# A change to a kernel

A Trainium2 kernel in raw Bass. Each change is traced through the code before it is run; then its result is given, and at the end why.

## The inputs

From the reference program:

~~~python
kernel_name = 'mk_decoder_preln_d1_seqx_r2_4d5424'
~~~

The reference program's inputs, by name, type and shape:

~~~text
x: float32 [4, 1024, 512]
ctx_1024: float32 [4, 64, 512]
L0_attn_W_qkv: float32 [512, 3072]
L0_attn_W_out: float32 [1024, 512]
L0_xattn_Wq: float32 [512, 512]
L0_xattn_Wk: float32 [512, 512]
L0_xattn_Wv: float32 [512, 512]
L0_xattn_Wo: float32 [512, 512]
L0_xattn_bo: float32 [512]
L0_xattn_Wbeta: float32 [16, 512]
L0_xattn_bbeta: float32 [16]
L0_xattn_Walpha: float32 [16, 512]
L0_xattn_balpha: float32 [16]
L0_xattn_gq: float32 [32]
L0_xattn_bq: float32 [32]
L0_xattn_gk: float32 [32]
L0_xattn_bk: float32 [32]
L0_ffn_router_w: float32 [512, 8]
L0_ffn_router_b: float32 [8]
L0_ffn_we_gate: float32 [8, 512, 512]
L0_ffn_we_up: float32 [8, 512, 512]
L0_ffn_we_down: float32 [8, 512, 512]
~~~

## The kernel

This version passes the check below. Parts that the changes do not touch are left out, as marked.

~~~python
from contextlib import ExitStack
import concourse.bass as bass
from concourse import mybir
import numpy as np
F32 = mybir.dt.float32
F32R = mybir.dt.float32r
BF16 = mybir.dt.bfloat16
I32 = mybir.dt.int32
U32 = mybir.dt.uint32
ALU = mybir.AluOpType
ACT = mybir.ActivationFunctionType
AXX = mybir.AxisListType.X
P = 128
B, T, D = 4, 1024, 512
TOK = B * T
NT = TOK // P
ET = D // P
H, HD = 16, 64
SCALE = HD ** -0.5
assert SCALE == 0.125
GH = 4
G = H // GH
QT = T // P
GW = 3 * GH * HD
WCOLS = ET * GW
XH, XD = 16, 32
TC = 64
CT = B * TC // P
NE = 8
BLK = 256
REG = TOK + BLK
NBLK = (2 * TOK) // BLK + NE - 1
NTAB = NBLK + 3
EPS = 1e-5
EPS_NORM = 1e-12
HW = D + 4
C_TOK, C_TOP, C_GAP = D, D + 1, D + 2
CREDIT = 2
MASKED = -1e30
def program(nc, io):
    dram = {}
    def scratch(name, shape, dt):
        dram[name] = nc.dram_tensor("scr_" + name, shape, dt).ap()
        return dram[name]
    scratch("xnT", (B, D, T), F32)
    scratch("kc", (B * TC, D), F32)
    scratch("vc", (B * TC, D), F32)
# ... lines 48 to 75 stand in the diff
        self.nc, self.name, self.ctx, self.sems = nc, name, ExitStack(), []
# ... lines 77 to 83 left out
    def sb(self, name, shape, dt=F32):
        return self.ctx.enter_context(self.nc.sbuf_tensor(self.name + name, shape, dt))
    def ps(self, name, shape, dt=F32):
        return self.ctx.enter_context(self.nc.psum_tensor(self.name + name, shape, dt))
    def sem(self, name):
        self.sems.append(self.nc.alloc_semaphore(self.name + name))
        return self.sems[-1]
def wait_alone(eng, sem, value, counter):
    eng.wait_ge(sem, value)
    eng.sem_inc(counter, 1)
class Chain:
    def __init__(self, eng, sem, base=0, counter=None):
        self.eng, self.sem, self.base, self.n, self.counter = eng, sem, base, 0, counter
    def do(self, ins):
        ins.then_inc(self.sem, 1)
        self.n += 1
        return self.n
# ... lines 101 to 108 left out
def context_phase(nc, io, dram, scan, early):
    with Room(nc, "c_") as rm:
        xT, wq, wv = early["xT"], early["wq"], early["wv"]
        xt = rm.sb("xt", [P, QT, D])
        xn = rm.sb("xn", [P, 2, D])
        raw = rm.sb("raw", [P, 2, T])
# ... lines 115 to 127 left out
        ident = rm.sb("ident", [P, P])
# ... lines 129 to 141 left out
        s_any = rm.sem("any")
# ... lines 143 to 145 left out
        s_whi = rm.sem("whi")
# ... lines 147 to 155 left out
        s_id = rm.sem("id")
# ... lines 157 to 274 left out
        def _(dve):
# ... lines 276 to 311 left out
            for c in range(CT):
# ... lines 313 to 333 left out
                dve.tensor_tensor(heads(kn[:, c, :]), heads(kx[:, :]), per_head(st[:, 5, :]),
                                  ALU.mult).then_inc(s_kn, 1)
                dve.wait_ge(s_kn, c + 1)
            for c in range(CT):
                dve.wait_ge(s_g2, c + 1)
                ch.step(dve.tensor_scalar(gt2[:, c, :], gt2[:, c, :], 1.0, None, ALU.add))
                dve.reciprocal(gt[:, c, :], gt2[:, c, :]).then_inc(s_g3, 1)
# ... lines 341 to 351 stand in the diff
        mv = rm.sb("mv", [P, 2])
        nw = rm.sb("nw", [P, 5])
        rot = rm.sb("rot", [P, 4, T], F32R)
        qs = rm.sb("qs", [P, 2, T], F32R)
        kh = rm.sb("kh", [P, 2, T], F32R)
        kl = rm.sb("kl", [P, 2, T], F32R)
        v2 = rm.sb("v2", [P, 2, QT, GH, 2, HD], F32R)
# ... lines 359 to 363 left out
        rT = rm.sb("rT", [P, P])
        nmax = rm.sb("nmax", [P, GH * QT])
        ident = rm.sb("ident", [P, P])
# ... lines 367 to 371 left out
        S = [rm.ps(f"S{i}", [P, T // (1 + i)]) for i in range(2)]
# ... lines 373 to 378 left out
        s_sc = rm.sem("sc")
# ... lines 380 to 382 left out
        s_wlow = rm.sem("wlow")
        s_xlow = rm.sem("xlow")
        s_zfull = rm.sem("zfull")
        s_zfree = rm.sem("zfree")
        s_rm = rm.sem("rm")
        s_radd = rm.sem("radd")
        s_rhi = rm.sem("rhi")
        s_rot = rm.sem("rot")
# ... lines 391 to 399 left out
        s_otmp = rm.sem("otmp")
# ... lines 401 to 406 stand in the diff
        s_mv = rm.sem("mv")
# ... lines 408 to 412 left out
        NG = B * G
        U = NG * GH * QT
        GU = GH * QT
# ... lines 416 to 421 left out
        def tile_of(u):
            return ORDER[u % QT]
# ... lines 424 to 473 left out
        zi = {c: z for z, c in enumerate(zorder)}
# ... lines 475 to 493 left out
        wcount, xcount = {}, {}
# ... lines 495 to 510 left out
        def _(sp):
# ... lines 512 to 527 left out
            def store(k):
# ... lines 529 to 532 left out
                sp.dma_start(dram["attT"][t:t + 2, o * HD:(o + 1) * HD, f * P:(f + 1) * P]
                             .rearrange("a d t -> d a t"),
# ... lines 535 to 543 stand in the diff
                sp.dma_start(xt[:, m % 2, :, :].rearrange("p e t -> p (e t)"), io["x"][T + m * P:T + (m + 1) * P, :]).then_inc(s_x[m % 2], 16)
# ... lines 545 to 551 left out
            for half in range(2):
                for b in range(B):
                    p0 = half * B * XH + b * XH
                    dst = slice(p0, p0 + XH)
# ... lines 556 to 563 left out
            for u in range(U + 6):
# ... lines 565 to 571 left out
                    fetch_tile(tile_in(u, 0))
# ... lines 573 to 579 stand in the diff
                sp.wait_ge(s_xst[i], 16 * QT * (B - 1))
        @block.gpsimd
        def _(gp):
# ... lines 583 to 588 left out
            def load(k):
                p = pieces[k]
                if k >= 2:
                    q = pieces[k - 2]
                    if q[0] == "x":
                        gp.wait_ge(s_xlow, xcount[q])
                    else:
                        gp.wait_ge(s_wlow, wcount[q])
                if p[0] == "x":
                    for i in range(2):
                        gp.wait_ge(s_xst[i], 16 * QT * p[1])
                    src = dram["xnT"][p[1], p[2] * P:(p[2] + 1) * P, :]
                elif p[0] == "wq":
                    src = io["wqk"][pair_of(p[1])]
                else:
                    src = io["wv"][p[1] % G]
                gp.dma_start(raw[:, k % 2, :], src).then_inc(s_load[k % 2], 16)
# ... lines 606 to 616 left out
            gp.affine_select(out=identb[:, :], in_=identb[:, :], compare_op=ALU.not_equal, fill=1.0,
                             base=0, pattern=[[-1, P]], channel_multiplier=1).then_inc(s_pool, 1)
            gp.affine_select(out=maskb[:, :], in_=maskb[:, :], compare_op=ALU.is_ge, fill=MASKED,
                             base=0, pattern=[[-1, P]], channel_multiplier=1).then_inc(s_pool, 1)
# ... lines 621 to 632 left out
            def norm_tile(m):
# ... lines 634 to 640 left out
                gp.tensor_scalar(xt[:, m % 2, :, :], xt[:, m % 2, :, :], mv[:, 0:1], nw[:, 3:4], ALU.subtract,
                                 ALU.mult).then_inc(s_xn, 1)
# ... lines 643 to 645 left out
            low(pieces[0])
# ... lines 647 to 652 stand in the diff
                ch.step(gp.tensor_tensor(bv[:, :, :], bv[:, :, :],
                                         scan["ab"][:, 0, :].unsqueeze(2).broadcast_to([P, TC, half]), ALU.mult))
            def context_row(t):
                kt = scan["k2"][:, t:t + 1, :].broadcast_to([P, half, XD])
# ... lines 657 to 669 left out
            for u in range(U):
# ... lines 671 to 675 left out
                for p in splits(u):
# ... lines 677 to 682 stand in the diff
                    context_row(2 * (u // (2 * QT)) + u % (2 * QT) // 14)
            for a in range(2):
# ... lines 685 to 690 stand in the diff
            pe.wait_ge(s_pool, 6)
# ... lines 692 to 695 left out
            def z_ready(z):
                if zi[z] >= 2:
                    pe.wait_ge(s_zfree, zi[z] - 1)
# ... lines 699 to 723 left out
            def scores(u):
# ... lines 725 to 732 left out
                for c0 in range(0, cols, 512):
                    c1 = min(cols, c0 + 512)
# ... lines 735 to 739 left out
            def turn(u):
                qt = tile_of(u)
                k = pt_index(u)
                pe.wait_ge(s_exp, u + 1)
                for s in range(uses[u % QT]):
                    if k + s >= 2:
                        pe.wait_ge(s_ptlo, k + s - 1)
                    for kt in range(4 * s, min(qt + 1, 4 * s + 4)):
                        mm = pe.transpose(PT[(k + s) % 2][:, (kt % 4) * P:(kt % 4 + 1) * P],
                                          pb[u % 2][:, kt * P:(kt + 1) * P], ident[:, :])
                    mm.then_inc(s_ptfull, 1)
# ... lines 751 to 822 left out
        def _(act):
# ... lines 824 to 838 left out
            def rope_high(i, c):
# ... lines 840 to 843 left out
                for r in range(2):
                    act.activation(rot[:, r, c * 512:(c + 1) * 512], tmp[:, c, r, :],
                                   ACT.Copy).then_inc(s_rhi, 1)
            def v_high(n, j):
                act.wait_ge(s_zfull, zi[("v", n, j)] + 1)
                if n >= 2 and j == 0:
                    act.wait_ge(s_pv, (n - 1) * GU // 2)
                act.activation(v2[:, n % 2, 2 * j:2 * j + 2, :, 0, :],
                               zbank(("v", n, j))[:, :].rearrange("p (t h d) -> p t h d", t=2, h=GH),
                               ACT.Copy).then_inc(s_vhi, 1)
            def exps(u):
                act.wait_ge(s_nb, u + 1)
# ... lines 856 to 862 stand in the diff
            def part_high(u):
                qt, k, pair = tile_of(u), pt_index(u), pair_at(u)
# ... lines 865 to 894 left out
        def _(dve):
# ... lines 896 to 901 left out
            def rope_mult(i, j):
                c, a = j // 2, j % 2
                z = ("q", i, j)
                first, second = (cos, sin) if a == 0 else (sin, cos)
# ... lines 906 to 945 left out
                                      ALU.subtract).then_inc(s_ptlo, 1)
# ... lines 947 to 953 stand in the diff
                if k >= 4:
                    dve.wait_ge(s_ost[k % 4], 16 * (k // 4))
                dve.tensor_tensor(ot[:, k % 4, :], O[0:HD, 0:2 * P], otmp[:, :], ALU.add).then_inc(s_ofree, 1)
# ... lines 957 to 960 left out
            for u in range(U + 6):
# ... lines 962 to 976 left out
                if 2 <= u < U + 2:
                    part_low(u - 2)
                if u < U:
# ... lines 980 to 988 stand in the diff
        att = rm.sb("att", [P, 2, 8, P])
        rb = rm.sb("rb", [P, 2, 8, P])
        ap = rm.sb("ap", [P, 2, 2, 8, P], F32R)
        x = rm.sb("x", [P, 2, D])
        x2 = rm.sb("x2", [P, 2, D])
        x2b = rm.sb("x2b", [P, 4, D])
# ... lines 995 to 999 left out
# ... lines 1000 to 1007 stand in the diff
        bo = rm.sb("bo", [P, D])
        gq = rm.sb("gq", [P, 1])
        bq = rm.sb("bq", [P, 1])
        ident = rm.sb("ident", [P, P])
# ... lines 1012 to 1015 left out
# ... lines 1016 to 1022 stand in the diff
# ... lines 1023 to 1030 left out
        top8 = rm.sb("top8", [P, QT, NE])
        ix8 = rm.sb("ix8", [P, NE], U32)
# ... lines 1033 to 1048 left out
        pA = [rm.ps(f"A{i}", [P, 512]) for i in range(2)]
# ... lines 1050 to 1056 stand in the diff
            "bn mv sd rs n2 hn "
            "T nhi nlo Q "
# ... lines 1059 to 1061 left out
            "sc0 sc1 sc2 sc3 scd "
            "st30 st31 "
# ... lines 1064 to 1072 stand in the diff
            for i in range(LAG):
                step(0, i)
            with eng.Fori(0, B - 1) as r:
# ... lines 1076 to 1079 left out
        def here(r, j):
            return j >= 0 and (not isinstance(r, int) or r * QT + j < NT)
        def after(r, j, n):
            return not isinstance(r, int) or r * QT + j >= n
# ... lines 1084 to 1096 left out
        def turned(kind, r, j):
            at, base = nth(turns, r, 3, kind, j)
            return base + at + 1 + CR
        order = [(k, i) for i in range(NT + LAG) for k in range(2) if 0 <= i - 2 * k < NT]
        def lnorm(r, i, k):
            at, base = nth(order, r, 2, k, i)
            return base + at + 1
        def memory_of(r, i):
            if i == 2:
                return 0
            return r + 1 if i == 2 + QT and here(r, QT) else None
        def product_bank(i, q):
            return (pA[(i + 1) % 2], pM)[q % 2]
# ... lines 1110 to 1158 stand in the diff
            sp.dma_start(dram["hs"][NE * REG:NE * REG + BLK, :].rearrange("(a p) d -> p a d", p=P),
# ... lines 1160 to 1167 left out
        def _(gp):
            pool = Chain(gp, s["pool"])
            pool.do(gp.memset(bd[:, :, :], 0.0))
            pool.do(gp.memset(zero[:, :, :], 0.0))
            pool.do(gp.memset(eps[:, :], EPS))
            pool.do(gp.memset(tri[:, :], 1.0))
# ... lines 1174 to 1180 stand in the diff
                                     base=0, pattern=[[1, NE], [-1, NE]], channel_multiplier=0))
            pool.do(gp.affine_select(out=tri[:, :], in_=tri[:, :], compare_op=ALU.is_ge, fill=0.0,
                                     base=-1, pattern=[[1, P]], channel_multiplier=-1))
# ... lines 1184 to 1196 stand in the diff
                gp.tensor_tensor(att[:, j % 2, :, :], att[:, j % 2, :, :], rb[:, j % 2, :, :],
# ... lines 1198 to 1203 stand in the diff
                        gp.wait_ge(s["x3"], t - 3 + CR)
                    gp.tensor_tensor(x2b[:, i % 4, :], x2[:, i % 2, :], bo[:, :], ALU.add).then_inc(s["x2b"], 1)
                if here(r, i - 1):
                    j = i - 1
                    gp.wait_ge(s["hrs"], t)
                    if after(r, j, 2):
                        gp.wait_ge(s["T"], turned("q", r, j - 2))
                    gp.tensor_tensor(qn[:, j % 2, :].rearrange("p (h j) -> p h j", h=XH),
                                     qc[:, j % 2, :].rearrange("p (h j) -> p h j", h=XH),
                                     hs3[:, j % 2, :].unsqueeze(2).broadcast_to([P, XH, XD]),
                                     ALU.mult).then_inc(s["qn"], 1)
                if here(r, i + 2):
                    att_scale(r, i + 2)
                if here(r, i - 4):
                    j = i - 4
                    wait_alone(gp, s["pos"], t - 4 + 1 + CR, s["any"])
# ... lines 1220 to 1241 stand in the diff
                pe.matmul(out, lhs(0), rhs(1), start=False, stop=False)
                return pe.matmul(out, lhs(1), rhs(0), start=False, stop=k == n - 1)
            def step(r, i):
                t = r * QT + i
                def turn(kind, lag, src, ready):
                    pe.wait_ge(s[ready], t - lag + 1)
                    wait_turn(pe, r, kind, i - lag)
                    for e in range(ET):
                        mm = pe.transpose(pT[slot(kind, r, i - lag)][:, e * P:(e + 1) * P],
                                          src[:, e * P:(e + 1) * P], ident[:, :])
# ... lines 1252 to 1259 stand in the diff
                if here(r, i):
                    pe.wait_ge(s["alo"], t + 1 + CR)
                    pe.wait_ge(s["x2"], t - 1 + CR)
                    att_out(0, 4)
                if here(r, i - 2):
                    turn("q", 2, qn[:, (i - 2) % 2, :], "qn")
                if here(r, i):
# ... lines 1267 to 1272 stand in the diff
                        pe.wait_ge(s["x3"], t - 2 + CR)
                    for q in range(4):
                        if q >= 2:
                            pe.wait_ge(s["mwl"], 4 * b + q - 1 + CR)
# ... lines 1277 to 1283 stand in the diff
                    pe.matmul(pW[:, 0:NE], tri[:, :], msum[:, i % 2, :], start=True, stop=False)
# ... lines 1285 to 1295 stand in the diff
                    pe.wait_ge(s["x3"], t - 2 + CR)
# ... lines 1297 to 1313 left out
        def _(act):
# ... lines 1315 to 1324 stand in the diff
                act.wait_ge(s["an"], t + 1)
                act.wait_ge(s["x2"], t - 1 + CR)
                act.activation(ap[:, j % 2, 0, :, :], att[:, j % 2, :, :], ACT.Copy).then_inc(s["ahi"], 1)
            def step(r, i):
                t = r * QT + i
                if here(r, i - 1):
                    act.wait_ge(s["T"], turned("n", r, i - 1))
                    act.wait_ge(s["qc"], t - 2 + CR)
                    act.activation(nT[:, (i - 1) % 2, 0, :, :],
# ... lines 1334 to 1339 stand in the diff
                    act.activation(qf[:, :], pT[slot("q", r, i - 2)][:, :], ACT.Identity, bias=bq[:, 0:1],
                                   scale=gq[:, 0:1]).then_inc(s["qf"], 1)
                    act.wait_ge(s["x3"], t - 3 + CR)
                    act.wait_ge(s["qf"], t - 1 + CR)
                    act.activation(qT[:, i % 2, 0, :, :], qf[:, :].rearrange("p (e t) -> p e t", e=ET),
                                   ACT.Copy).then_inc(s["qhi"], 1)
# ... lines 1346 to 1378 left out
        def _(dve):
            for k in ("x2", "x3", "alo", "nlo", "qc", "rt", "pos", "mwl"):
# ... lines 1381 to 1395 stand in the diff
                                  ap[:, j % 2, 0, :, :].bitcast(F32), ALU.subtract).then_inc(s["alo"], 1)
            def norm(r, i, k, src, dst, sem):
                c = lnorm(r, i, k)
                dve.bn_stats(st[:, k, :], src).then_inc(s["bn"], 1)
                wait_alone(dve, s["bn"], c, s["any"])
                dve.bn_aggr(mv[:, k, :], st[:, k, :]).then_inc(s["mv"], 1)
                dve.wait_ge(s["sd"], c)
                dve.reciprocal(rs[:, k:k + 1], sd[:, k:k + 1]).then_inc(s["rs"], 1)
                dve.wait_ge(s["rs"], c)
                dve.tensor_scalar(dst, src, mv[:, k, 0:1], rs[:, k:k + 1], ALU.subtract,
                                  ALU.mult).then_inc(s[sem], 1)
            def step(r, i):
# ... lines 1408 to 1435 left out
                if here(r, i - 1):
# ... lines 1437 to 1451 left out
                    dve.tensor_reduce(hs1[:, j % 2, :], sq[:, :].rearrange("p (h j) -> p h j", h=XH), AXX,
                                      ALU.add).then_inc(s["hvar"], 1)
                    dve.wait_ge(s["hsd"], c)
                    dve.reciprocal(hs3[:, j % 2, :], hs2[:, j % 2, :]).then_inc(s["hrs"], 1)
                if here(r, i - 2):
# ... lines 1457 to 1459 left out
                    dve.wait_ge(s["x2b"], c)
                    dve.wait_ge(s[f"st3{j % 2}"], 16 * (r * QT // 2 + j // 2 + 1))
# ... lines 1462 to 1477 stand in the diff
                    u = (r * QT + j) * 4
# ... lines 1479 to 1489 stand in the diff
                    dve.wait_ge(s["dc"], u + 4)
                    dve.scalar_tensor_tensor(out=msum[:, j % 2, :], in0=iota8[:, :], scalar=idx[:, j % 2, 1:2],
                                             in1=m1[:, :], op0=ALU.is_equal, op1=ALU.add
# ... lines 1493 to 1531 left out
            ch.do(dve.tensor_scalar(route["expert"][:, :], E, NE - 1.0, None, ALU.min))
# ... lines 1533 to 1536 left out
            ch.step(dve.scalar_tensor_tensor(out=t0, in0=E, scalar=float(REG), in1=before,
                                             op0=ALU.mult, op1=ALU.add))
            ch.step(dve.tensor_copy(route["tab"][:, 1, :], t0))
def expert_phase(nc, io, dram, route):
# ... lines 1541 to 1549 stand in the diff
        side = rm.sb("side", [P, RT])
# ... lines 1551 to 1559 left out
        ident = rm.sb("ident", [P, P])
        part = rm.sb("part", [P, 1], I32)
        partf = rm.sb("partf", [P, 1])
        same = rm.sb("same", [P, NTAB])
        first = rm.sb("first", [P, NTAB])
        source = rm.sb("source", [P, 3, NTAB], I32)
        ix = rm.sb("ix", [P, 3], I32)
# ... lines 1567 to 1570 left out
        CR = 2
# ... lines 1572 to 1575 left out
        def _(sp):
# ... lines 1577 to 1580 left out
            sp.dma_start(ident[:, :], io["ident"]).then_inc(s["id"], 16)
            load_rows(0)
            with sp.Fori(0, NBLK) as j:
                wait_alone(sp, s["Th"], 2 * j + 2, s["any"])
                wait_alone(sp, s["nxt"], j + 1, s["any"])
# ... lines 1586 to 1588 left out
        def _(gp):
# ... lines 1590 to 1601 stand in the diff
                                      bass.IndirectOffsetOnAxis(ap=dest[:, t:t + 1], axis=0),
                                      y[:, t, :], None, compute_op=ALU.add).then_inc(s[f"st{t}"], 16)
            point(0)
            gp.wait_ge(s["ix"], 1)
            for k in range(3):
                fetch(k)
            for k in range(3):
                gp.wait_ge(s[f"raw{k}"], 16)
# ... lines 1610 to 1689 left out
        def _(act):
            act.sem_inc(s["y"], CR)
            def turn_high(j, t):
                act.wait_ge(s["Th"], 2 * j + t + 1)
                act.wait_ge(s["U"], 2 * j + t - 1 + CR)
                act.activation(hT[:, t, 0, :], pT[1][:, :], ACT.Copy).then_inc(s["thi"], 1)
            def act_high(j, t):
                act.wait_ge(s["Ta"], 2 * j + t + 1)
                act.wait_ge(s["Y"], 2 * j + t - 1 + CR)
                act.activation(aT[:, t, 0, :], pT[0][:, :], ACT.Copy).then_inc(s["ahi"], 1)
# ... lines 1700 to 1706 stand in the diff
            def row_out(j, t):
                act.wait_ge(s["Y"], 2 * j + t + 1 + CR)
                act.wait_ge(s["added"], j + 1)
                act.activation(y[:, t, :], pY[t][:, :], ACT.Copy, scale=wt[:, t:t + 1]).then_inc(s["y"], 1)
# ... lines 1711 to 1730 left out
        def _(dve):
            for k in ("tlo", "mul", "alo", "G", "U", "Y"):
                dve.sem_inc(s[k], CR)
            dve.sem_inc(s["added"], 1)
# ... lines 1735 to 1741 left out
                                  ALU.subtract).then_inc(s["alo"], 1)
# ... lines 1743 to 1749 stand in the diff
                dve.wait_ge(s["sil"], 2 * j + t + 1)
                dve.tensor_tensor(a32[:, t, :], pU[t][:, :], sil[:, t, :], ALU.mult).then_inc(s["mul"], 1)
            def keep_side(j):
                dve.wait_ge(s["rows"], 16 * (j + 1))
                dve.tensor_copy(nxt[:, :, :], rows[:, :, D:HW]).then_inc(s["nxt"], 1)
            ch = Chain(dve, s["src"])
            ch.do(dve.tensor_scalar(same[:, 0:1], route["expert"][:, 0:1], 0.0, None, ALU.is_equal))
# ... lines 1757 to 1772 stand in the diff
                turn_low(0, t)
# ... lines 1774 to 1824 left out
        "gq": np.tile(a["L0_xattn_gq"], P // XD)[:, None], "bq": np.tile(a["L0_xattn_bq"], P // XD)[:, None],
# ... lines 1826 to 1832 left out
    io = {n[3:]: nc.dram_tensor(n, x.shape, mybir.dt.from_np(x.dtype), kind="ExternalInput").ap()
          for n, x in arrays.items()}
# ... lines 1835 to 1838 left out
~~~

## The check

Each version is built for the chip and then run in the instruction-level simulator with its race detector on. The run must end, and the outputs must be finite and agree with the reference within bounds. A version can fail by a data race, a semaphore race, a deadlock, NaN or inf, wrong values, a read of memory that it has not written, or a refusal by the build. The simulator fills memory that was never written with NaN and refuses most reads of bytes that still belong to an earlier tile. The race detector takes semaphore waits and drains, with what follows from them, as order. Queue order serves between TensorE's matmuls and transposes, except in the row-tile case below; on another engine it does not order a compute instruction's write after an earlier compute instruction's read, whatever the distance. It also counts as data races, when nothing orders them, two engines on one PSUM bank and 32-partition quadrant, reads included; two matmuls from different row tiles of one tiling mode into one bank and quadrant; and two Pool instructions in which different Q7 cores both read or both write the same 16 partitions, the cores being counted from each operand's start partition. A wait on an engine's compute instruction covers its earlier compute instructions. Most reads of SBUF or PSUM bytes last written under another tensor's name are refused, padding included.

## Change 1, to the kernel above

~~~diff
--- before.py
+++ after.py
@@ -48,28 +48,29 @@
     scratch("ba", (2 * XH, B * TC), F32)
     scratch("mem", (B, XH, XD, XD), F32)
     scratch("attT", (NT, P, 8 * P), F32)
-    scratch("rinv", (H, B, QT, P), F32)
+    scratch("rinv", (B * QT, 2, 8 * P), F32)
     scratch("hs", (NE * REG + BLK, HW), F32)
     with ExitStack() as keep:
-        scan = {
-            "k2": keep.enter_context(nc.sbuf_tensor("scan_k", [P, TC, XD], F32)),
-            "v2": keep.enter_context(nc.sbuf_tensor("scan_v", [P, TC, XD // 2], F32)),
-            "ab": keep.enter_context(nc.sbuf_tensor("scan_ab", [P, 2, TC], F32)),
-        }
         early = {
             "xT": keep.enter_context(nc.sbuf_tensor("early_xT", [P, 2, ET, T], F32R)),
             "wq": keep.enter_context(nc.sbuf_tensor("early_wq", [P, 2, ET, 2 * P], F32R)),
             "wv": keep.enter_context(nc.sbuf_tensor("early_wv", [P, 2, ET, GH * HD], F32R)),
+            "stage": keep.enter_context(nc.sbuf_tensor("early_stage", [P, 3, ET * D], F32)),
         }
-        context_phase(nc, io, dram, scan, early)
-        attention_phase(nc, io, dram, scan, early)
-    with ExitStack() as keep:
+        with ExitStack() as first:
+            scan = {
+                "k2": first.enter_context(nc.sbuf_tensor("scan_k", [P, TC, XD], F32)),
+                "v2": first.enter_context(nc.sbuf_tensor("scan_v", [P, TC, XD // 2], F32)),
+                "ab": first.enter_context(nc.sbuf_tensor("scan_ab", [P, 2, TC], F32)),
+            }
+            context_phase(nc, io, dram, scan, early)
+            attention_phase(nc, io, dram, scan, early)
         route = {
             "expert": keep.enter_context(nc.sbuf_tensor("expert", [P, NTAB], F32)),
             "tab": keep.enter_context(nc.sbuf_tensor("tab", [P, 4, NTAB], I32)),
-            "raw": keep.enter_context(nc.sbuf_tensor("raw", [P, 2, ET * D], F32)),
+            "raw": early["stage"],
         }
-        memory_phase(nc, io, dram, route)
+        memory_phase(nc, io, dram, route, early)
         expert_phase(nc, io, dram, route)
 class Room:
     def __init__(self, nc, name):
@@ -341,11 +342,11 @@
 def attention_phase(nc, io, dram, scan, early):
     with Room(nc, "a_") as rm:
         wq, wv, xT = early["wq"], early["wv"], early["xT"]
-        raw = rm.sb("raw", [P, 2, T])
-        cos = rm.sb("cos", [P, T])
-        sin = rm.sb("sin", [P, T])
+        stage = early["stage"]
+        raw = stage[:, 0, :].rearrange("p (a n) -> p a n", a=2)
+        cos, sin = stage[:, 1, 0:T], stage[:, 1, T:2 * T]
+        tmp = stage[:, 2, :].rearrange("p (c r n) -> p c r n", c=2, r=2)
         scl = rm.sb("scl", [P, 1])
-        tmp = rm.sb("tmp", [P, 2, 2, 512])
         part = rm.sb("part", [P, 2, 512])
         xt = rm.sb("xt", [P, 2, ET, P])
         bst = rm.sb("bst", [P, 6])
@@ -401,6 +402,7 @@
         s_ofree = rm.sem("ofree")
         s_ost = [rm.sem(f"ost{i}") for i in range(4)]
         s_rst = rm.sem("rst")
+        s_wm = rm.sem("wm")
         s_scan = rm.sem("scan")
         s_x = [rm.sem(f"x{i}") for i in range(2)]
         s_bn = rm.sem("bn")
@@ -535,9 +537,8 @@
                              ot[:, k % 4, :].rearrange("d (a t) -> d a t", a=2)).then_inc(s_ost[k % 4], 16)
             def store_sums(b):
                 sp.wait_ge(s_zfree, zi[("s", b, 0)] + 1)
-                for g in range(G):
-                    sp.dma_start(dram["rinv"][g * GH:(g + 1) * GH, b:b + 1, :, :].rearrange("h o q p -> h (o q) p"),
-                                 rT[g * GH * QT:(g + 1) * GH * QT, :]).then_inc(s_rst, 16)
+                sp.dma_start(dram["rinv"][b * QT:(b + 1) * QT, :, :].rearrange("q a (f p) -> (q a f) p", p=P),
+                             rT[:, :]).then_inc(s_rst, 16)
             def fetch_tile(m):
                 if m >= 2:
                     sp.wait_ge(s_xst[m % 2], 32 * (m // 2))
@@ -573,7 +574,7 @@
                 for a in range(2):
                     if tile_in(u, 11 + 4 * a) is not None:
                         store_tile(tile_in(u, 11 + 4 * a), a)
-            sp.wait_ge(s_rst, 16 * G * B)
+            sp.wait_ge(s_rst, 16 * B)
             for i in range(4):
                 sp.wait_ge(s_ost[i], 16 * NPAIR // 4)
             for i in range(2):
@@ -647,6 +648,14 @@
             ch = Chain(gp, s_sc)
             half = XD // 2
             bv = scan["v2"]
+            def load_next():
+                last = NG * GH // 2 - 1
+                gp.wait_ge(s_zfree, zi[("q", last, 3)] + 1)
+                gp.wait_ge(s_rot, 4 * (last + 1))
+                gp.wait_ge(s_wlow, len(wcount))
+                for k in range(6):
+                    gp.dma_start(stage[:, k // 2, k % 2 * T:(k % 2 + 1) * T],
+                                 io["wmem"][k // 3][:, k % 3 * T:(k % 3 + 1) * T]).then_inc(s_wm, 16)
             def context_start():
                 gp.wait_ge(s_scan, 16 * 32)
                 ch.do(gp.memset(M[:, :, :], 0.0))
@@ -677,6 +686,8 @@
                     low(p)
                 if tile_in(u, 5) is not None:
                     norm_tile(tile_in(u, 5))
+                if u == U - 16:
+                    load_next()
                 if u == 9:
                     context_start()
                 if u % (2 * QT) in (11, 14):
@@ -685,6 +696,7 @@
                 gp.dma_start(dram["mem"][:, :, a * half:(a + 1) * half, :].rearrange("b h i j -> (b h) (i j)"),
                              M[a * 64:(a + 1) * 64, :, :].rearrange("p i j -> p (i j)")).then_inc(s_mem, 16)
             gp.wait_ge(s_mem, 32)
+            gp.wait_ge(s_wm, 96)
         @block.tensor
         def _(pe):
             pe.wait_ge(s_const, 48)
@@ -856,7 +868,8 @@
                 if u >= 2:
                     act.wait_ge(s_ptfull, pt_index(u - 1))
                 cols = (tile_of(u) + 1) * P
-                b, col = u // (GU * G), u % (GU * G) // QT * QT + tile_of(u)
+                b, h = u // (GU * G), u % (GU * G) // QT
+                col = tile_of(u) * H + h % 2 * (H // 2) + h // 2
                 act.activation(pb[u % 2][:, 0:cols], S[u % 2][:, 0:cols], ACT.Exp,
                                bias=nmax[:, u % GU:u % GU + 1], scale=1.0,
                                accum_out=rsum[:, b % 2, col:col + 1]).then_inc(s_exp, 1)
@@ -947,7 +960,7 @@
             def sums(b):
                 dve.wait_ge(s_zfull, zi[("s", b, 0)] + 1)
                 if b:
-                    dve.wait_ge(s_rst, 16 * G * b)
+                    dve.wait_ge(s_rst, 16 * b)
                 dve.reciprocal(rT[:, :], zbank(("s", b, 0))[:, 0:P]).then_inc(s_zfree, 1)
             def out_add(k):
                 dve.wait_ge(s_otmp, k + 1)
@@ -980,9 +993,8 @@
                     for p in splits(u):
                         if p[0] == "x":
                             x_low(p)
-def memory_phase(nc, io, dram, route):
+def memory_phase(nc, io, dram, route, early):
     with Room(nc, "m_") as rm:
-        ww = rm.sb("ww", [P, 2, 2 * WCOLS], F32R)
         mw = rm.sb("mw", [P, 2, ET, D], F32R)
         bd = rm.sb("bd", [P, XH // 4, P])
         wo = rm.sb("wo", [P, ET, D])
@@ -1000,8 +1012,8 @@
         qf = rm.sb("qf", [P, D])
         qT = rm.sb("qT", [P, 2, 2, ET, P], F32R)
         x3 = rm.sb("x3", [P, 2, D])
-        hn = rm.sb("hn", [P, QT, HW])
-        tok = rm.sb("tok", [P, QT])
+        hn = rm.sb("hn", [P, 4, HW])
+        tok = rm.sb("tok", [P, 4])
         hT = rm.sb("hT", [P, 2, ET, P])
         rw = rm.sb("rw", [P, ET, NE])
         rbias = rm.sb("rbias", [P, NE])
@@ -1016,7 +1028,7 @@
         iota8 = rm.sb("iota8", [P, NE])
         base = rm.sb("base", [P, NE])
         it = rm.sb("it", [P, NTAB], I32)
-        itok = rm.sb("itok", [P, QT], I32)
+        itok = rm.sb("itok", [P, 4], I32)
         itf = rm.sb("itf", [P, NTAB])
         thr = rm.sb("thr", [P, TOK // BLK])
         over = rm.sb("over", [P, NE, TOK // BLK])
@@ -1050,7 +1062,7 @@
         pQ, pM, pR, pW = (rm.ps(n, [P, 512]) for n in "QMRW")
         pT = [rm.ps(f"T{i}", [P, 512]) for i in range(2)]
         names = (
-            "any c pool w wh wl "
+            "any c id pool wh wl "
             "bd mwp mwh mwl "
             "attl0 attl1 xl0 xl1 "
             "an ahi alo A x2 x2b "
@@ -1064,9 +1076,17 @@
             "tot tb fin zero aux pre"
         ).split()
         s = {k: rm.sem(k) for k in names}
-        WPIECE = 2 * WCOLS // 3
-        hnf = hn[:, :, :].rearrange("p t d -> p (t d)")
-        wraw = [hnf[:, 0:WPIECE], hnf[:, WPIECE:2 * WPIECE], x2b[:, :, :].rearrange("p t d -> p (t d)")]
+        def weights(a, k):
+            return early["xT"][:, a, k, :] if k < ET else (
+                early["wq" if k == ET else "wv"][:, a, :, :].rearrange("p e n -> p (e n)"))
+        def loaded(k):
+            return early["stage"][:, k // 2, k % 2 * T:(k % 2 + 1) * T]
+        def ww(a, f):
+            half = slice(f % 2 * D, (f % 2 + 1) * D)
+            if f < 8:
+                return early["xT"][:, a, f // 2, half]
+            e = slice((f - 8) % 2 * 2, (f - 8) % 2 * 2 + 2)
+            return early["wq" if f < 10 else "wv"][:, a, e, :].rearrange("p e n -> p (e n)")
         CR = 2
         LAG = 4
         def sweep(eng, step):
@@ -1110,49 +1130,51 @@
         block = rm.ctx.enter_context(nc.Block())
         @block.sync
         def _(sp):
-            for i in range(3):
-                for a in range(2):
-                    c0, c1 = max(i * WPIECE, a * WCOLS), min((i + 1) * WPIECE, (a + 1) * WCOLS)
-                    if c0 < c1:
-                        sp.dma_start(wraw[i][:, c0 - i * WPIECE:c1 - i * WPIECE],
-                                     io["wmem"][a][:, c0 - a * WCOLS:c1 - a * WCOLS]).then_inc(s["w"], 16)
-            for dst, src in ((wo[:, :, :], io["woT"].rearrange("(e p) n -> p e n", p=P)),
-                             (rw[:, :, :], io["rw"].rearrange("(e p) n -> p e n", p=P)),
-                             (rbias[:, :], io["rb"].partition_broadcast(P)),
-                             (bo[:, :], io["bo"].partition_broadcast(P)),
-                             (gq[:, :], io["gq"]), (bq[:, :], io["bq"]), (ident[:, :], io["ident"])):
-                sp.dma_start(dst, src).then_inc(s["c"], 16)
-            sp.wait_ge(s["pool"], 13)
+            sp.dma_start(ident[:, :], io["ident"]).then_inc(s["id"], 16)
             def load_memory(b):
                 for h in range(4):
                     src = dram["mem"][bass.ds(b, 1)].rearrange("o (q h) i j -> h (o i) q j", h=4)[h]
                     sp.dma_start(bd[32 * h:32 * h + 32, :, 32 * h:32 * h + 32], src).then_inc(s["bd"], 16)
-            def load(r, j):
+            def load_att(r, j):
                 t = r * QT + j
                 wait_alone(sp, s["ahi"], t - 1 + CR, s["any"])
                 wait_alone(sp, s["alo"], t - 1 + CR, s["any"])
-                wait_alone(sp, s["x2"], t - 1 + CR, s["any"])
                 a = dram["attT"][bass.ds(t, 1), :, :].rearrange("o p (f t) -> p (o f) t", t=P)
                 sp.dma_start(att[:, j % 2, :, :], a).then_inc(s[f"attl{j % 2}"], 16)
-                d = dram["rinv"].rearrange("h b q p -> h (b q) p")[:, bass.ds(t, 1), :]
-                d = d.rearrange("(f a) o p -> a (o f) p", a=2)
+                d = dram["rinv"][bass.ds(t, 1), :, :].rearrange("o a n -> a (o n)")
                 for a in range(2):
-                    sp.dma_start(rb[a * 64:(a + 1) * 64, j % 2, :, :],
+                    sp.dma_start(rb[a * 64:(a + 1) * 64, j % 2, :, :].rearrange("p f t -> p (f t)"),
                                  d[a].partition_broadcast(64)).then_inc(s[f"attl{j % 2}"], 16)
+            def load_x(r, j):
+                t = r * QT + j
+                wait_alone(sp, s["x2"], t - 1 + CR, s["any"])
                 sp.dma_start(x[:, j % 2, :], io["x"][bass.ds(t * P, P), :]).then_inc(s[f"xl{j % 2}"], 16)
             def step(r, i):
                 if i == LAG and here(r, QT):
                     wait_alone(sp, s["mwp"], 4 * (r + 1) + CR, s["any"])
                     load_memory(r + 1)
+                if here(r, i + 3):
+                    load_att(r, i + 3)
                 if here(r, i + 2):
-                    load(r, i + 2)
+                    load_x(r, i + 2)
                 if here(r, i - 2):
                     t = r * QT + i - 2
                     wait_alone(sp, s["x3"], t + 1 + CR, s["any"])
                     sp.dma_start(io["out"][bass.ds(t * P, P), :], x3[:, i % 2, :]).then_inc(s[f"st3{i % 2}"], 16)
+            load_att(0, 0)
+            load_x(0, 0)
+            for dst, src in ((bo[:, :], io["bo"].partition_broadcast(P)),
+                             (wo[:, :, :], io["woT"].rearrange("(e p) n -> p e n", p=P))):
+                sp.dma_start(dst, src).then_inc(s["c"], 16)
+            load_att(0, 1)
+            load_x(0, 1)
+            for dst, src in ((gq[:, :], io["gq"]), (bq[:, :], io["bq"]),
+                             (rw[:, :, :], io["rw"].rearrange("(e p) n -> p e n", p=P)),
+                             (rbias[:, :], io["rb"].partition_broadcast(P))):
+                sp.dma_start(dst, src).then_inc(s["c"], 16)
+            sp.wait_ge(s["pool"], 13)
             load_memory(0)
-            for j in range(2):
-                load(0, j)
+            load_att(0, 2)
             sweep(sp, step)
             for i in range(2):
                 sp.wait_ge(s[f"st3{i}"], 16 * (B * QT // 2 + 1))
@@ -1174,7 +1196,7 @@
             pool.do(gp.memset(ones[:, :], 1.0))
             pool.do(gp.memset(cum[:, :], 0.0))
             pool.do(gp.iota(it[:, :], pattern=[[1, NTAB]], base=0, channel_multiplier=0))
-            pool.do(gp.iota(itok[:, :], pattern=[[P, QT]], base=-QT * P, channel_multiplier=1))
+            pool.do(gp.iota(itok[:, :], pattern=[[P, 4]], base=-4 * P, channel_multiplier=1))
             pool.do(gp.memset(lower[:, :, :], 1.0))
             pool.sync()
             pool.do(gp.affine_select(out=lower[:, :, :], in_=lower[:, :, :], compare_op=ALU.is_ge, fill=0.0,
@@ -1184,13 +1206,13 @@
             pool.step(gp.tensor_copy(itf[:, :], it[:, :]))
             pool.step(gp.tensor_copy(tok[:, :], itok[:, :]))
             pool.do(gp.tensor_scalar(zero[:, :, C_TOK:C_TOK + 1], tok[:, 0:BLK // P].unsqueeze(2),
-                                     float(TOK + QT * P), None, ALU.add))
+                                     float(TOK + 4 * P), None, ALU.add))
             pool.do(gp.tensor_copy(iota8[:, :], itf[:, 0:NE]))
             pool.do(gp.tensor_scalar(thr[:, :], itf[:, 0:TOK // BLK], float(BLK), None, ALU.mult))
             pool.step(gp.tensor_scalar(base[:, :], itf[:, 0:NE], float(REG), None, ALU.mult))
-            gp.wait_ge(s["c"], 16 * 7)
-            gp.sem_inc(s["scd"], QT)
-            for k in range(2):
+            gp.sem_inc(s["scd"], 2)
+            gp.wait_ge(s["wl"], 6)
+            for k in range(3):
                 gp.dma_start(route["raw"][:, k, :], io["we"][0, k]).then_inc(s["pre"], 16)
             def att_scale(r, j):
                 gp.wait_ge(s[f"attl{j % 2}"], 48 * (r * QT // 2 + j // 2 + 1))
@@ -1198,6 +1220,9 @@
                                  ALU.mult).then_inc(s["an"], 1)
             def step(r, i):
                 t = r * QT + i
+                if here(r, i - 4) and after(r, i - 4, 2):
+                    gp.wait_ge(s[f"sc{(i - 6) % 4}"], 32 * (r * QT // 4 + (i - 6) // 4 + 1))
+                    gp.sem_inc(s["scd"], 1)
                 if here(r, i):
                     gp.wait_ge(s["x2"], t + 1 + CR)
                     if after(r, i, 4):
@@ -1220,22 +1245,19 @@
                     for k in range(2):
                         gp.indirect_dma_start(dram["hs"][:, :],
                                               bass.IndirectOffsetOnAxis(ap=pi[:, j % QT, k:k + 1], axis=0),
-                                              hn[:, j % QT, :], None).then_inc(s[f"sc{j % 4}"], 16)
-                    if after(r, j, 2):
-                        gp.wait_ge(s[f"sc{(j - 2) % 4}"], 32 * (r * QT // 4 + (j - 2) // 4 + 1))
-                        gp.sem_inc(s["scd"], 1)
-            for j in range(2):
-                att_scale(0, j)
+                                              hn[:, j % 4, :], None).then_inc(s[f"sc{j % 4}"], 16)
+            att_scale(0, 0)
+            att_scale(0, 1)
+            gp.wait_ge(s["c"], 16 * 6)
             sweep(gp, step)
             for k in range(4):
                 gp.wait_ge(s[f"sc{k}"], 32 * NT // 4)
-            gp.wait_ge(s["pre"], 32)
+            gp.wait_ge(s["pre"], 48)
         @block.tensor
         def _(pe):
             pe.sem_inc(s["mwp"], CR)
             pe.sem_inc(s["T"], CR)
-            pe.wait_ge(s["wl"], 3)
-            pe.wait_ge(s["c"], 16 * 7)
+            pe.wait_ge(s["id"], 16)
             pe.wait_ge(s["pool"], 17)
             def parts(out, lhs, rhs, k, n):
                 pe.matmul(out, lhs(0), rhs(0), start=k == 0, stop=False)
@@ -1252,8 +1274,10 @@
                     mm.then_inc(s["T"], 1)
                 def att_out(f0, f1):
                     for f in range(f0, f1):
+                        if isinstance(r, int) and r * QT + i == 0 and f % 2 == 0:
+                            pe.wait_ge(s["wl"], f // 2 + 1)
                         mm = parts(pA[i % 2][:, :], lambda a: ap[:, i % 2, a, f, :],
-                                   lambda a: ww[:, a, f * D:(f + 1) * D], f, 8)
+                                   lambda a: ww(a, f), f, 8)
                     return mm
                 if here(r, i - 1):
                     turn("n", 1, n2[:, (i - 1) % 2, :], "n2")
@@ -1267,6 +1291,8 @@
                     att_out(4, 8).then_inc(s["A"], 1)
                 b = memory_of(r, i)
                 if b is not None:
+                    if isinstance(b, int) and b == 0:
+                        pe.wait_ge(s["c"], 16 * 6)
                     pe.wait_ge(s["bd"], 64 * (b + 1))
                     pe.wait_ge(s["x2"], t + CR)
                     if here(r, i - 3):
@@ -1277,7 +1303,7 @@
                         pe.matmul(product_bank(i, q)[:, :], bd[:, q, :], wo[:, q, :], start=True, stop=True
                                   ).then_inc(s["mwp"], 1)
                 if here(r, i - 3):
-                    turn("h", 3, hn[:, (i - 3) % QT, :], "hn")
+                    turn("h", 3, hn[:, (i - 3) % 4, :], "hn")
                 if here(r, i - 4):
                     pe.wait_ge(s["ms"], t - 4 + 1)
                     pe.wait_ge(s["pos"], t - 4 + CR)
@@ -1285,11 +1311,13 @@
                     pe.matmul(pW[:, 0:NE], ones[:, :], cum[:, :], start=False, stop=True
                               ).then_inc(s["rank"], 1)
                 if here(r, i - 1):
+                    if isinstance(r, int) and r * QT + i == 1:
+                        pe.wait_ge(s["wl"], 6)
                     pe.wait_ge(s["nlo"], t + CR)
                     pe.wait_ge(s["qc"], t - 1 + CR)
                     for e in range(ET):
                         mm = parts(pQ[:, :], lambda a: nT[:, (i - 1) % 2, a, e, :],
-                                   lambda a: ww[:, a, (8 + e) * D:(9 + e) * D], e, ET)
+                                   lambda a: ww(a, 8 + e), e, ET)
                     mm.then_inc(s["Q"], 1)
                 if here(r, i - 2):
                     pe.wait_ge(s["qlo"], t - 1)
@@ -1315,10 +1343,8 @@
             act.sem_inc(s["qf"], CR)
             act.sem_inc(s["hT"], CR)
             act.sem_inc(s["ahi"], CR)
-            act.wait_ge(s["w"], 64)
-            for i in range(3):
-                act.activation(ww[:, 0, i * WPIECE:(i + 1) * WPIECE], wraw[i], ACT.Copy).then_inc(s["wh"], 1)
-            act.wait_ge(s["c"], 16 * 7)
+            for k in range(6):
+                act.activation(weights(0, k), loaded(k), ACT.Copy).then_inc(s["wh"], 1)
             act.wait_ge(s["pool"], 17)
             def att_high(r, j):
                 t = r * QT + j
@@ -1334,6 +1360,8 @@
                                    pT[slot("n", r, i - 1)][:, :].rearrange("p (e t) -> p e t", e=ET),
                                    ACT.Copy).then_inc(s["nhi"], 1)
                 if here(r, i - 2):
+                    if isinstance(r, int) and r * QT + i == 2:
+                        act.wait_ge(s["c"], 16 * 6)
                     act.wait_ge(s["T"], turned("q", r, i - 2))
                     if after(r, i - 2, 1):
                         act.wait_ge(s["qlo"], t - 2)
@@ -1381,15 +1409,12 @@
                 dve.sem_inc(s[k], CR)
             dve.sem_inc(s["st30"], 16)
             dve.sem_inc(s["st31"], 16)
-            for i in range(3):
-                o = slice(i * WPIECE, (i + 1) * WPIECE)
-                dve.wait_ge(s["wh"], i + 1)
-                dve.tensor_tensor(ww[:, 1, o], wraw[i], ww[:, 0, o].bitcast(F32),
+            for k in range(6):
+                dve.wait_ge(s["wh"], k + 1)
+                dve.tensor_tensor(weights(1, k), loaded(k), weights(0, k).bitcast(F32),
                                   ALU.subtract).then_inc(s["wl"], 1)
             dve.wait_ge(s["pool"], 17)
-            dve.wait_ge(s["wl"], 3)
-            dve.tensor_copy(hn[:, :, D:HW], tok[:, :].unsqueeze(2).broadcast_to([P, QT, HW - D])).then_inc(s["aux"], 1)
-            dve.wait_ge(s["c"], 16 * 7)
+            dve.tensor_copy(hn[:, :, D:HW], tok[:, :].unsqueeze(2).broadcast_to([P, 4, HW - D])).then_inc(s["aux"], 1)
             def att_low(r, j):
                 dve.wait_ge(s["ahi"], r * QT + j + 1 + CR)
                 dve.tensor_tensor(ap[:, j % 2, 1, :, :], att[:, j % 2, :, :],
@@ -1462,16 +1487,18 @@
                     dve.tensor_tensor(x3[:, j % 2, :], pM[:, :], x2b[:, j % 4, :], ALU.add).then_inc(s["x3"], 1)
                     dve.wait_ge(s["x3"], c + CR)
                     dve.wait_ge(s["scd"], c)
-                    norm(r, i, 1, x3[:, j % 2, :], hn[:, j % QT, 0:D], "hn")
+                    norm(r, i, 1, x3[:, j % 2, :], hn[:, j % 4, 0:D], "hn")
                     if after(r, j, 1):
                         dve.wait_ge(s["aux"], 3 * (r * QT + j - 1) + 1)
                     else:
                         dve.wait_ge(s["aux"], 1)
-                    dve.tensor_scalar(hn[:, j % QT, C_TOK:C_TOK + 1], hn[:, j % QT, C_TOK:C_TOK + 1],
-                                      float(QT * P), None, ALU.add).then_inc(s["aux"], 1)
+                    dve.tensor_scalar(hn[:, j % 4, C_TOK:C_TOK + 1], hn[:, j % 4, C_TOK:C_TOK + 1],
+                                      float(4 * P), None, ALU.add).then_inc(s["aux"], 1)
                 if here(r, i - 3):
                     j = i - 3
                     c = r * QT + j + 1
+                    if isinstance(r, int) and r * QT + j == 0:
+                        dve.wait_ge(s["c"], 16 * 6)
                     dve.wait_ge(s["R"], c)
                     dve.tensor_tensor(lg[:, :], pR[:, 0:NE], rbias[:, :], ALU.add).then_inc(s["rt"], 1)
                     wait_alone(dve, s["rt"], c + CR, s["any"])
@@ -1479,11 +1506,11 @@
                     dve.max(top8[:, j % QT, :], lg[:, :]).then_inc(s["dc"], 1)
                     wait_alone(dve, s["dc"], u + 1, s["any"])
                     dve.max_index(ix8[:, :], top8[:, j % QT, :], lg[:, :]).then_inc(s["dc"], 1)
-                    dve.tensor_tensor(hn[:, j % QT, C_GAP:C_GAP + 1], top8[:, j % QT, 0:1],
+                    dve.tensor_tensor(hn[:, j % 4, C_GAP:C_GAP + 1], top8[:, j % QT, 0:1],
                                       top8[:, j % QT, 1:2], ALU.subtract).then_inc(s["aux"], 1)
                     dve.wait_ge(s["dc"], u + 2)
                     dve.tensor_copy(idx[:, j % 2, :], ix8[:, :]).then_inc(s["dc"], 1)
-                    dve.tensor_copy(hn[:, j % QT, C_TOP:C_TOP + 1], ix8[:, 0:1]).then_inc(s["aux"], 1)
+                    dve.tensor_copy(hn[:, j % 4, C_TOP:C_TOP + 1], ix8[:, 0:1]).then_inc(s["aux"], 1)
                     dve.wait_ge(s["dc"], u + 3)
                     dve.tensor_scalar(m1[:, :], iota8[:, :], idx[:, j % 2, 0:1], None,
                                       ALU.is_equal).then_inc(s["dc"], 1)
@@ -1541,9 +1568,7 @@
     with Room(nc, "e_") as rm:
         WM = ET * D
         RT = BLK // P
-        raw2 = rm.sb("raw2", [P, WM])
-        raw = [route["raw"][:, 0, :], route["raw"][:, 1, :], raw2[:, :]]
-        first2 = rm.sb("first2", [P, 1])
+        raw = route["raw"]
         w = rm.sb("w", [P, 3, 2, WM], F32R)
         rows = rm.sb("rows", [P, RT, HW])
         nxt = rm.sb("nxt", [P, RT, 4])
@@ -1590,12 +1615,12 @@
             gp.iota(part[:, :], pattern=[[0, 1]], base=0, channel_multiplier=1).then_inc(s["part"], 1)
             gp.wait_ge(s["part"], 1)
             gp.tensor_copy(partf[:, :], part[:, :]).then_inc(s["part"], 1)
-            gp.wait_ge(s["src"], 9)
+            gp.wait_ge(s["src"], 7)
             we = io["we"].rearrange("e k p n -> (e k p) n")
             def point(j):
                 gp.tensor_copy(ix[:, :].unsqueeze(2), source[:, :, bass.ds(j, 1)]).then_inc(s["ix"], 1)
             def fetch(k):
-                gp.indirect_dma_start(raw[k], None, we, bass.IndirectOffsetOnAxis(ap=ix[:, k:k + 1], axis=0),
+                gp.indirect_dma_start(raw[:, k, :], None, we, bass.IndirectOffsetOnAxis(ap=ix[:, k:k + 1], axis=0),
                                       bounds_check=NE * 3 * P - 1, oob_is_err=False).then_inc(s[f"raw{k}"], 16)
             def add_rows(t):
                 gp.indirect_dma_start(io["out"][:, :],
@@ -1700,7 +1725,7 @@
             def weight_high(j, k, done):
                 act.wait_ge(s[f"raw{k}"], 16 * (j + 1))
                 act.wait_ge(s[done], 2 * j + CR)
-                act.activation(w[:, k, 0, :], raw[k], ACT.Copy).then_inc(s[f"whi{k}"], 1)
+                act.activation(w[:, k, 0, :], raw[:, k, :], ACT.Copy).then_inc(s[f"whi{k}"], 1)
             def silu(j, t):
                 act.wait_ge(s["G"], 2 * j + t + 1 + CR)
                 act.activation(sil[:, t, :], pG[t][:, :], ACT.Silu).then_inc(s["sil"], 1)
@@ -1743,7 +1768,7 @@
             def weight_low(j, k, h):
                 dve.wait_ge(s[f"whi{k}"], j + 1)
                 c = slice(h * HALF, (h + 1) * HALF)
-                dve.tensor_tensor(w[:, k, 1, c], raw[k][:, c], w[:, k, 0, c].bitcast(F32),
+                dve.tensor_tensor(w[:, k, 1, c], raw[:, k, c], w[:, k, 0, c].bitcast(F32),
                                   ALU.subtract).then_inc(s[f"wlo{k}"], 1)
             def mult(j, t):
                 dve.wait_ge(s["U"], 2 * j + t + 1 + CR)
@@ -1757,16 +1782,12 @@
             ch.step(dve.tensor_tensor(same[:, 1:NTAB], route["expert"][:, 1:NTAB], route["expert"][:, 0:NTAB - 1],
                                       ALU.is_equal))
             ch.step(dve.tensor_scalar(first[:, :], route["expert"][:, :], float(3 * P), None, ALU.mult))
-            ch.do(dve.tensor_scalar(first2[:, :], route["expert"][:, 0:1], float(3 * P), float(2 * P), ALU.mult,
-                                    ALU.add))
             ch.step(dve.scalar_tensor_tensor(out=first[:, :], in0=same[:, :], scalar=float(SKIP), in1=first[:, :],
                                              op0=ALU.mult, op1=ALU.add))
             dve.wait_ge(s["part"], 2)
             for k in range(3):
                 dve.tensor_scalar(source[:, k, :], first[:, :], partf[:, 0:1], float(k * P), ALU.add,
                                   ALU.add).then_inc(s["src"], 1)
-            dve.wait_ge(s["src"], 8)
-            dve.tensor_tensor(source[:, 2, 0:1], first2[:, :], partf[:, 0:1], ALU.add).then_inc(s["src"], 1)
             keep_side(0)
             for t in range(RT):
                 weight_low(0, 0, t)
~~~

### Trace

1. Hunks in order.
- `rinv` becomes `(B*QT, 2, 8*P)`. `early["stage"]` is new, [P,3,2048] fp32. `scan` moves to an inner stack, `early` outlives both phases, and `route["raw"]` is the stage.
- Attention: `raw`, `cos`, `sin`, `tmp` become stage views. `s_wm` is new. `store_sums` issues one DMA and its `s_rst` waits shrink. `load_next` is new at `u == U - 16`. `rsum` gets a new `col`.
- Memory: `ww` is dropped for `early` bytes. `hn`, `tok`, `itok` go from 8 to 4 slots. `s["w"]` is replaced by `s["id"]`, and `c` counts 6 DMAs. `load` is split, with `att` three ahead. `scd` starts at 2 and its increment moves to the head of the gp step. `pre` loads 3 pieces.
- Expert: `raw2` and `first2` go, and `src` waits for 7.

2. Space. `early` was 32768 + 8192 + 8192 = 49152 bytes; the stage adds 24576, giving 73728. Attention gives back raw 8192, cos 4096, sin 4096 and tmp 8192, exactly 24576. Memory formerly held `ww` 49152 and `raw` 16384, 65536 in all; now it holds 73728, and `hn` falls from 16512 to 8256, with 32 more from `tok` and `itok`: net −96. Expert grows by 49152, since 57344 is added and 8192 of `raw2` goes; its printed large tensor `w` is 49152, well below 208 KiB with the stage. Context gains 24576, and its list is left out, so that total cannot be formed.

3. Row sums. U = 16·32 = 512. `col = tile*16 + (h%2)*8 + h//2`. The store views rinv as "(q a f) p", row q·16 + a·8 + f, which is the same number. The reader takes `d[a]`, 1024 long, as (f, p) for 64 partitions of parity a. attT is written at `o * HD` partitions and block f, so h = 2f + a as before. One DMA per b makes `16 * b` and `16 * B` right.

4. `load_next`: can it overwrite live data? cos and sin are last read when q bank ("q",31,3) is multiplied, covered by `s_zfree`. tmp is covered by `s_rot, 4 * (last + 1)` = 128; the increments are left out, while `rope_high` shows 4 parts per pair (2 c × 2 r), which matches. raw is covered by `s_wlow, len(wcount)`; earlier x pieces are covered because `load(k)` waits for piece k−2. Pair 31 serves units 496..511, so its weights and rotation are needed before unit 496. The piece schedule itself is left out. `s_wm` reaches 6·16 = 96, awaited at the end of gp.

5. Weight layout. Piece k holds `wmem[k//3]` columns k%3·1024, so loaded(k) is chunks f = 2k, 2k+1 of 12. `ww(a,f)` for f < 8 gives `xT[:, a, f//2, half]`; f = 8, 9 give wq rows 0:2 and 2:4; f = 10, 11 give wv likewise, 2·256 = 512 columns each. Names stay `early_*`, so no foreign-name read arises. PE waits `wl` ≥ f//2+1 at tile 0 (1, 2, 3, 4) and 6 before the first Q. DVE waits `wh` before each low, so `wl` covers ACT's write too. `pre` overwrites the stage only after `wl` ≥ 6, after all reads by DVE and, through `wh`, ACT.

6. Removed `c` waits. Six DMAs: bo, wo, gq, bq, rw, rbias. bo is read by gp after `16 * 6`; wo and rw by PE after its wait at i = 2 (rw is needed at i ≥ 3); gq and bq by ACT after its wait at i = 2; rbias by DVE at tile 0. ident is waited through `id`. SP issues all six before any blocking wait: load_att(0,1) needs `ahi` ≥ 2, given by the CR credit.

7. `scd` with 4 slots: does starting at 2 deadlock? DVE waits `scd` ≥ c, and c is pinned by `s["x3"], c + CR` just after tile t's x3, so c = t + 1. Tile 2, in DVE step 4, needs 3. With increments only from tile 2 on, the first would come at gp step 6, behind x2 of tile 5, which would be a cycle.

8. That count is corrected by `after`: for a loop register r it returns True. LAG is 4, so gp steps 4 and 5 run inside `Fori`. At r = 0, i = 4 the wait is 32·(0 + (−2)//4 + 1) = 0 and the increment happens; i = 5 does the same. So `scd` at the head of gp step i is i − 1: 3, 4, 5 for i = 4, 5, 6. Tile t = i − 2 needs i − 1, and that increment follows the scatter of tile i − 6 = t − 4, exactly the previous owner of the slot. At r = 1, i = 4 the wait is sc2 ≥ 64, tiles 2 and 6. The last tile, 31, needs 32 and gets it at gp step 33.

9. Can DVE step i wait for gp step i's head? gp step i−1 needs x2(i−1), hrs(i−2), pos(i−5) and attl(i+1). The last comes from sp step i−2, which waits for `alo` of tile i−1. All lie no later than DVE step i−1, so no cycle appears.

10. Other hn users. PE transposes tile t−4 before R, which DVE awaited in an earlier step. `C_TOK` starts at p + 128·slot − 512 and gains 512 per reuse, giving 128t + p. The zero rows add TOK + 512 back.

11. `load_att` reuses slot t−2 after `ahi` and `alo` of t−2, which follow `an`. The preload covers tiles 0, 1, 2 and the sweep starts at 3. attl is 48 per tile, so its waits hold. The largest index in the loop is 16 + 14 = 30.

12. Expert: increments are same0, same, first, the merge and three sources = 7. Block 0 with expert 0 skips all three pieces, now all preloaded, and `pre` is waited to 48.

13. Weighing: the riskiest new access is the DVE write into 4-slot `hn` against the outstanding scatter, closed by `gp.wait_ge(s[f"sc{(i - 6) % 4}"], ...)` before the `scd` increment. The remaining risks are the context phase's unseen space and the unseen `s_rot` count. No printed line leads to a failure, so a pass is expected.

Verdict before the run: it passes the check (chance of passing: 80 in 100).

### Result

The version passed the check.

## Why change 1 passed

A near version failed with a data race:

~~~text
RaceCondition: Single-core race (core 0)
WRITE(m_hn) without proper synchronization with prior op READ(m_hn) that updates m_sc0 to 32, but this WRITE only waited on m_sc0 >= 0. The prior op is SDMA packets on SWDGE queue 0 (qPoolDynamic) engines 0,1,2,3,4,5,6,7,8,9,10,11,12,13,14,15 (#72 on engine 0).
Prior Instruction I-27507 :  PL DMACopy out=[dt.float32@scr_hs_set:[[516, 35072], [1, 516]]] in=[dt.float32@m_hn_set:[[2064, 128], [1, 516]], dt.int32@m_pi_set+1:[[16, 128], [1, 1]], R[Pool_last_index_27505]] queue=qPoolDynamic mode=Copy oob_is_err=True cce_op=AluOpType.bypass single_packet=False ant_dge_precooked=False  update:S[m_sc0]+=16
[cut]
~~~

From that version to this one:

~~~diff
--- before.py
+++ after.py
@@ -1211,5 +1211,5 @@
             pool.do(gp.tensor_scalar(thr[:, :], itf[:, 0:TOK // BLK], float(BLK), None, ALU.mult))
             pool.step(gp.tensor_scalar(base[:, :], itf[:, 0:NE], float(REG), None, ALU.mult))
-            gp.sem_inc(s["scd"], 4)
+            gp.sem_inc(s["scd"], 2)
             gp.wait_ge(s["wl"], 6)
             for k in range(3):
~~~

The likeliest place to break was the cut of `hn` from 8 slots to 4. DVE's `norm` then overwrites the slot of tile t−4, which an indirect DMA may still be reading. Two lines hold it: `gp.sem_inc(s["scd"], 2)`, and the `sc` wait before each increment at the head of the gp step.

Inside `Fori`, `r` is no int, so `after` is true. Gp steps 4 and 5 therefore increment after waits for 0, and `scd` after the head of step i is i − 1. DVE's tile t needs t + 1. Step t + 2 supplies it, after waiting for the scatter of tile t − 4, the slot's last owner.

The near version started at 4. Tile t was then released by step t, two tiles early. Tile 4 needs 5, which step 4 gave after a wait of 0 on `sc2`. The message agrees: a write of `m_hn` against a DMA read that takes `m_sc0` to 32, with only `m_sc0 >= 0` waited. The pair is likely tile 4's write and tile 0's scatter.

The earlier kernel's `QT` start was also two tiles early. With eight slots, the `x2b` wait likely closed it, since gp had by then waited for tile t−7's scatter.

The decisive counts come from the code. That only the full increment means all of a DMA's data has landed is in the Trainium skill's DMA page, and the message names `m_sc0` at 32 for this read.

The trace in hindsight. The forecast was right. Step 8 decided it: it took `after` as true in the register loop, recounted `scd` as 3, 4, 5 for steps 4, 5, 6, and matched step t + 2 to the scatter of tile t − 4. That recount stands, and it is what the near version lacked.



Step 2 left the context total open and step 4 rested on the unseen `s_rot` increments and piece schedule. Step 9 relied on DVE's order of `att_low`, and step 11 on the loop bounds, both left out. The pass settles these for the build and the simulator only; nothing was run on a chip.

To carry over. When a ring of slots read by DMA is shortened, recount the credit semaphore against the guard's real value inside a register loop, and confirm that each release waits for the scatter of the slot's previous owner.
